# A change to a kernel

A Trainium2 kernel in Tile. Each change is traced through the code before it is run; then its result is given, and at the end why.

## The inputs

From the reference program:

~~~python
kernel_name = 'mk_gnn_ffn_d4_gnn_r32_202eb6'
~~~

The reference program's inputs, by name, type and shape:

~~~text
x: float32 [3125, 256]
src: int32 [50000]
dst: int32 [50000]
L0_gnn_W: float32 [256, 256]
L0_gnn_att_src: float32 [4, 64]
L0_gnn_att_dst: float32 [4, 64]
L0_gnn_bias: float32 [256]
L0_ffn_router_w: float32 [8, 256]
L0_ffn_w1: float32 [8, 256, 256]
L0_ffn_b1: float32 [8, 256]
L0_ffn_w2: float32 [8, 256, 256]
L0_ffn_b2: float32 [8, 256]
L1_gnn_W1: float32 [256, 256]
L1_gnn_a1_src: float32 [4, 64]
L1_gnn_a1_dst: float32 [4, 64]
L1_gnn_W2: float32 [256, 256]
L1_gnn_a2_src: float32 [1, 256]
L1_gnn_a2_dst: float32 [1, 256]
L1_ffn_U_i: float32 [256, 256]
L1_ffn_V_i: float32 [256, 256]
L1_ffn_b_i: float32 [256]
L1_ffn_U_f: float32 [256, 256]
L1_ffn_V_f: float32 [256, 256]
L1_ffn_b_f: float32 [256]
L1_ffn_U_c: float32 [256, 256]
L1_ffn_V_c: float32 [256, 256]
L1_ffn_b_c: float32 [256]
L1_ffn_U_o: float32 [256, 256]
L1_ffn_V_o: float32 [256, 256]
L1_ffn_b_o: float32 [256]
L2_gnn_W1: float32 [256, 256]
L2_gnn_b1: float32 [256]
L2_gnn_W2: float32 [256, 256]
L2_gnn_b2: float32 [256]
L2_gnn_W3: float32 [256, 256]
L2_gnn_b3: float32 [256]
L2_ffn_Wr: float32 [256, 8]
L2_ffn_br: float32 [8]
L2_ffn_ln_g: float32 [8, 256]
L2_ffn_ln_b: float32 [8, 256]
L2_ffn_W1: float32 [8, 256, 1024]
L2_ffn_b1: float32 [8, 1024]
L2_ffn_W2: float32 [8, 1024, 256]
L2_ffn_b2: float32 [8, 256]
L3_gnn_W: float32 [256, 256]
L3_ffn_Wg: float32 [256, 8]
L3_ffn_bg: float32 [8]
L3_ffn_W1: float32 [8, 256, 512]
L3_ffn_b1: float32 [8, 512]
L3_ffn_W2: float32 [8, 512, 256]
L3_ffn_b2: float32 [8, 256]
~~~

## The kernel

This version passes the check below. Parts that the changes do not touch are left out, as marked.

~~~python
from contextlib import ExitStack
import concourse.bass as bass
import concourse.tile as tile
from concourse import mybir
from concourse.ap import dram_disjoint_views
from concourse._compat import with_exitstack
from concourse.masks import make_identity
F32 = mybir.dt.float32
I32 = mybir.dt.int32
BF16 = mybir.dt.bfloat16
FP16 = mybir.dt.float16
AF = mybir.ActivationFunctionType
ALU = mybir.AluOpType
AX = mybir.AxisListType
PSUM = bass.MemoryType.PSUM
DRAM = bass.MemoryType.DRAM
P = 128
N = 3125
NT = 25
NP = NT * P
LAST = N - (NT - 1) * P
D = 256
KD = D // P
NH, HC = 4, 64
E = 8
EP, ET = 125, 400
DUMP = NP * NP
GRP = 5
WIN, HALF = 16, 100
CAP, RUN, PICK = 384, 32, 25
# ... lines 31 to 39 stand in the diff
FOUR = 4
SLOTS = (2 * N + E * (P - 1)) // P
PE_ONLY, SP_ONLY = (mybir.EngineType.PE,), (mybir.EngineType.SP,)
GROUPS, CHUNK = 2, 49
ROUNDS = 5
PARTS = 3
SKIP = 20
TOL = 2.0**-16
EPS = 1e-5
NEG = -1.0e30
TINY = 1e-25
def spans(width):
    return [(t, min(width, NT - t)) for t in range(0, NT, width)]
def even_spans(width, tiles=NT):
    count = -(-tiles // width)
    cuts = [-(-tiles * i // count) for i in range(count + 1)]
    return [(a, b - a) for a, b in zip(cuts, cuts[1:])]
class Net:
    def __init__(self, ctx, tc, w, out):
        self.tc, self.nc, self.w, self.out = tc, tc.nc, w, out
        nc = tc.nc
        const = ctx.enter_context(tc.tile_pool(name="const", bufs=1))
        dram = ctx.enter_context(tc.tile_pool(name="dram", bufs=1, space=DRAM))
        self.x = const.tile([P, NT, D], F32, name="x")
        self.ident = const.tile([P, P], F32, name="ident")
        make_identity(nc, self.ident)
        self.ones = const.tile([P, P], F32, name="ones")
        nc.vector.memset(self.ones, 1.0)
        self.expo = const.tile([P, NT], F32, name="expo")
        nc.vector.memset(self.expo, -0.5)
        self.flags = const.tile([1, 7], F32, name="flags")
        nc.vector.memset(self.flags, 0.0)
        self.deg = const.tile([P, NT], F32, name="deg")
        self.real = const.tile([P, NT], F32, name="real")
        nc.vector.memset(self.real, 1.0)
        nc.vector.tensor_reduce(self.real[:, NT - 1 :], self.ident[:, 0:LAST], AX.X, ALU.add)
        self.slots = dram.tile([E * EACH, D + 1], F32, name="slots")
        self.results = dram.tile([2 * NP + SLOTS * P, D], F32, name="results")
        self.after = const.tile([P, P], F32, name="after")
        nc.gpsimd.affine_select(
            out=self.after, in_=self.ones, compare_op=ALU.is_gt, fill=0.0, base=0,
            pattern=[[1, P]], channel_multiplier=-1,
        )
        self.from_ = const.tile([P, GROUPED, MANY], I32, name="from")
        self.within = const.tile([P, GROUPED, MANY], BF16, name="within")
        self.places = const.tile([P, GROUP], F32, name="places")
        nc.gpsimd.iota(
# ... lines 87 to 92 stand in the diff
        ]
        self.ct = dram.tile([DUMP + P, 1], F32, name="ct")
        self.ct16 = dram.tile([DUMP, 1], BF16, name="ct16")
        self.ident16 = const.tile([P, P], BF16, name="ident16")
        nc.vector.tensor_copy(self.ident16, self.ident)
        self.slot_views = dram_disjoint_views(self.slots, 8)
        self.result_views = dram_disjoint_views(self.results, 4)
        self.use_table(self.ct16)
    def use_table(self, of):
        self.ctm = of[0:DUMP, :].rearrange("(t p d) o -> p t (d o)", p=P, d=NP)
    def pool(self, ctx, name, bufs, **kw):
        if "space" not in kw:
            kw["reuse_waits"] = "tile"
        return ctx.enter_context(self.tc.tile_pool(name=name, bufs=bufs, **kw))
    def load(self, pool, name, shape, rearrange=None, **kw):
        t = pool.tile(shape, F32, name=name)
# ... lines 109 to 111 left out
    def load_matrix(self, pool, name, cols):
        return self.load(pool, name, [P, KD, cols], "(k p) o -> p k o", p=P)
    def load_row(self, pool, name, cols):
        t = pool.tile([P, cols], F32, name=name)
        self.nc.sync.dma_start(t, self.w[name].to_broadcast([P, cols]))
# ... lines 117 to 121 left out
        for t0 in range(0, NT - 1, 6):
# ... lines 123 to 164 left out
    def inverse_root(self, pool, to, var):
        nc, shape = self.nc, list(to.shape)
# ... lines 167 to 178 left out
        pt = psum.tile([P, KD, P], F32, name="tp", padded_shape=[P, 512 // P, P])
# ... lines 180 to 183 left out
    def in_line(self, turn, use, ahead=2):
# ... lines 185 to 193 left out
    def edges_by_window(self, ctx, c, keep):
        nc = self.nc
        psum = self.pool(ctx, "tabps", 2, space=PSUM)
        dram = self.pool(ctx, "tabdram", 1, space=DRAM)
        edges = self.w["edges"]
# ... lines 199 to 202 left out
        runs = dram.tile([RUNS, 2 * P], I32, name="runs")
# ... lines 204 to 206 left out
        def number(name, pattern, rows=P, to=None, channel=0):
            shape = [rows] + [size for step, size in pattern]
            t = c.tile(shape, F32, name=name)
            nc.gpsimd.iota(
                t, pattern=pattern, base=0, channel_multiplier=channel,
                allow_small_or_imprecise_dtypes=True,
# ... lines 213 to 215 left out
            short = to.tile(shape, FP16, name=name + "s")
# ... lines 217 to 219 left out
        base = number("base", [[WIN * HALF, 2]], HALF, channel=WIN)
# ... lines 221 to 229 left out
        three = [EP, 2 * HALF, ET // PICK]
# ... lines 231 to 235 left out
        some = c.tile([EP, 2 * HALF], F32, name="some")
        nc.vector.tensor_reduce(some, below, AX.X, ALU.add)
        row = c.tile([HALF, 3], I32, name="row")
# ... lines 239 to 246 left out
        two = GROUP // WIN
# ... lines 248 to 251 left out
        for m, cut in ((HALF, slice(0, 2)), (GROUPED, slice(2, 3))):
# ... lines 253 to 259 left out
        rows = c.tile([HALF, 3, MANY], I32, name="rows")
        for j in range(MANY):
# ... lines 262 to 264 left out
        return runs, rows, (base, base32), psum
    def edges_by_column(self, c, keep, after, runs, rows, bases, psum):
        nc = self.nc
        raw = c.tile([HALF, 2, CAP, 2], I32, name="raw")
        raw32 = c.tile([GROUPED, MANY * P, 2], I32, name="rawgroup")
        with self.tc.issue_after(self.last_pow):
            for i in range(2):
                for j in range(TILES):
                    nc.gpsimd.indirect_dma_start(
                        out=raw[:, i, j * P : (j + 1) * P].rearrange("p e c -> p (e c)"),
                        out_offset=None, in_=runs,
                        in_offset=bass.IndirectOffsetOnAxis(ap=rows[:, i, j : j + 1], axis=0),
                    )
            for j in range(MANY):
                nc.gpsimd.indirect_dma_start(
                    out=raw32[:, j * P : (j + 1) * P].rearrange("p e c -> p (e c)"),
                    out_offset=None, in_=runs,
                    in_offset=bass.IndirectOffsetOnAxis(
                        ap=rows[:GROUPED, 2, j : j + 1], axis=0
# ... lines 284 to 288 left out
    def numbers_by_group(self, c, keep, raw, base, psum):
        nc = self.nc
        sides = [GROUPED, MANY * P]
        source = c.tile(sides, F32, name="source")
        nc.vector.tensor_copy(source, raw[:, :, 0])
        nc.vector.tensor_scalar(source, source, 0.0, None, op0=ALU.max)
        rel = c.tile(sides, F32, name="relgroup")
        nc.vector.tensor_copy(rel, raw[:, :, 1])
        nc.vector.tensor_scalar(rel, rel, base, None, op0=ALU.subtract)
        inside = c.tile(sides, F32, name="insidegroup")
        nc.vector.tensor_scalar(inside, rel, 0.0, None, op0=ALU.is_ge)
        nc.vector.scalar_tensor_tensor(
            inside, rel, float(GROUP), inside, op0=ALU.is_lt, op1=ALU.mult
        )
        self.found = keep.tile([GROUPED, 1], F32, name="found")
# ... lines 304 to 309 stand in the diff
                nc.tensor.transpose(
                    pt[:, j * GROUPED : (j + 1) * GROUPED], of[:, j * P : (j + 1) * P],
                    self.ident[:GROUPED, :GROUPED],
                )
            nc.vector.tensor_copy(
                to, pt[:, : MANY * GROUPED].rearrange("p (j w) -> p w j", w=GROUPED)
            )
    def numbers_by_column(self, c, keep, raw, base, psum):
        nc = self.nc
        sides = [HALF, 2, CAP]
        part = c.tile(sides, I32, name="part")
        low = c.tile(sides, F32, name="low")
        nc.vector.tensor_scalar(part, raw[:, :, :, 0], P - 1, None, op0=ALU.bitwise_and)
        nc.vector.tensor_copy(low, part)
        high = c.tile(sides, F32, name="high")
        nc.vector.tensor_scalar(part, raw[:, :, :, 0], 7, None, op0=ALU.logical_shift_right)
        nc.vector.tensor_copy(high, part)
        rel = c.tile(sides, F32, name="rel")
        nc.vector.tensor_copy(rel, raw[:, :, :, 1])
        for i in range(2):
            nc.vector.tensor_scalar(
                rel[:, i], rel[:, i], base[:, i : i + 1], None, op0=ALU.subtract
            )
        inside = c.tile(sides, F32, name="inside")
        nc.vector.tensor_scalar(inside, rel, 0.0, None, op0=ALU.is_ge)
        nc.vector.scalar_tensor_tensor(
            inside, rel, float(WIN), inside, op0=ALU.is_lt, op1=ALU.mult
        )
        key = c.tile(sides, F32, name="key")
        nc.vector.scalar_tensor_tensor(key, high, float(WIN), rel, op0=ALU.mult, op1=ALU.add)
        for t in (key, rel):
            nc.vector.scalar_tensor_tensor(t, t, 1.0, inside, op0=ALU.add, op1=ALU.mult)
            nc.vector.tensor_scalar(t, t, -1.0, None, op0=ALU.add)
        turned = []
        for name, of in (("relt", rel), ("lowt", low), ("keyt", key)):
            to = keep.tile([P, 2 * HALF, TILES], FP16, name=name)
            for i in range(2):
                pt = psum.tile([P, 512], F32, name="tabp")
                for j in range(TILES):
                    nc.tensor.transpose(
                        pt[:, j * HALF : (j + 1) * HALF], of[:, i, j * P : (j + 1) * P],
                        self.ident[:HALF, :HALF],
                    )
                nc.scalar.copy(
# ... lines 354 to 356 left out
            turned.append(to)
        self.relt, self.lowt, self.keyt = turned
    def count_degrees(self, ctx, c):
        nc = self.nc
        relt = self.relt
        one = self.pool(ctx, "tabdeg", 1, space=PSUM)
# ... lines 363 to 367 left out
        quarter = HALF // 10
        four = [P, quarter, 2 * WIN, 2 * TILES]
        pairs = relt.rearrange("p (q two) j -> p q (two j)", two=2)
        def some(q0):
            hot = c.tile(four, BF16, name=f"same{q0 // quarter % 2}")
            nc.vector.tensor_tensor(
                hot, pairs[:, q0 : q0 + quarter].unsqueeze(2).to_broadcast(four),
                self.rows32.unsqueeze(1).to_broadcast(four), op=ALU.is_equal,
            )
            for q in range(q0, q0 + quarter):
                t, r = divmod(q, 4)
                for j in range(2 * TILES):
                    nc.tensor.matmul(
                        pd[r * 32 : (r + 1) * 32, t : t + 1], hot[:, q - q0, :, j], self.ones16,
                        start=(j == 0), stop=(j == 2 * TILES - 1), tile_position=(0, r * 32),
                    )
        def sums():
# ... lines 385 to 403 left out
            left = self.flags[:, 5:6]
# ... lines 405 to 411 left out
        for t0, n in spans(4):
            pr = psum.tile([P, 512], F32, name="tp")
# ... lines 414 to 432 left out
                cols = out.tile([P, NT, block * WIN], BF16, name="cols")
# ... lines 434 to 484 left out
            before = c.tile([P, P], F32, name="before")
# ... lines 486 to 524 left out
                    rel = wk.tile([EP, block], F32, name="rel")
# ... lines 526 to 536 left out
    def degrees(self, ctx, c, wk, di):
        nc = self.nc
        psum = self.pool(ctx, "degpsum", 1, space=PSUM)
        iota = c.tile([P, P], F32, name="iota")
# ... lines 541 to 545 left out
        parts = []
        for name, op, value in (
            ("tile", ALU.logical_shift_right, 7), ("row", ALU.bitwise_and, P - 1)
        ):
            nc.vector.tensor_scalar(half, di, value, None, op0=op)
            part = c.tile([EP, ET], F32, name=name)
# ... lines 552 to 555 left out
        for t0 in range(0, ET, eight):
            hot = []
            for part, size in zip(parts, (NT, P)):
                three = [EP, eight, size]
# ... lines 560 to 571 left out
    def table_columns(self, pool, t0, n, width, loops, few=GRP):
        nc = self.nc
        groups = []
        for s in range(0, NT, few):
# ... lines 576 to 580 left out
            for t in range(t0, t0 + n):
                if loops and s <= t < s + m:
                    own = c[:, t - s, (t - t0) * P : (t - t0 + 1) * P]
# ... lines 584 to 590 left out
    def parted(self, pool, to, src, t0, n):
        nc = self.nc
        for j in range(0, n, 2):
            m = min(2, n - j)
            high, mid, low = [to[:, t0 + j : t0 + j + m, i, :] for i in range(PARTS)]
            left = pool.tile([P, 2, D], F32, name="left")[:, :m, :]
# ... lines 597 to 601 left out
    def parts(hs, s):
# ... lines 603 to 605 left out
    def attention_weights(self, pool, name, att, nh):
        nc, width = self.nc, D // nh
        all_ = pool.tile([P, KD, nh * (width + 2)], F32, name=name + "x")
        wt = all_.rearrange("p k (h c) -> p k h c", h=nh)
        for k in range(KD):
            nc.sync.dma_start(
                wt[:, k, :, :width],
                self.w[name][k * P : (k + 1) * P, :].rearrange("p (h c) -> p h c", h=nh),
            )
        for i, a in enumerate(att):
            row = self.load_row(pool, a, D).rearrange("p (h c) -> p h c", h=nh)
            prod = pool.tile([P, KD, nh, width], F32, name=a + "prod")
            nc.vector.tensor_mul(
                prod, wt[:, :, :, :width], row.unsqueeze(1).to_broadcast([P, KD, nh, width])
            )
            nc.vector.tensor_reduce(wt[:, :, :, width + i], prod, AX.X, ALU.add)
        return all_
    def values(self, psum, xt, wt, hv, t):
        ph = psum.tile([P, 512], F32, name="tp")
        cols = wt.shape[-1]
        self.product(ph[:, :cols], xt, wt)
        self.nc.scalar.copy(hv[:, t].rearrange("p h c -> p (h c)"), ph[:, :cols])
    def prepare(self, pool, psum, name, nh, hv, rows):
        nc, width = self.nc, D // nh
        three = [P, NT, nh]
        sources, targets = hv[:, :, :, width], hv[:, :, :, width + 1]
        most = pool.tile([P, nh], F32, name=name + "most")
        nc.vector.tensor_reduce(most, sources.rearrange("p t h -> p h t"), AX.X, ALU.max)
        pt = psum.tile([P, 512], F32, name="tp")
        nc.tensor.transpose(pt[:nh, :P], most, self.ident)
        top = pool.tile([nh, 1], F32, name=name + "top")
        nc.vector.tensor_reduce(top, pt[:nh, :P], AX.X, ALU.max)
        diag = pool.tile([nh, nh], F32, name=name + "diag")
        nc.vector.tensor_scalar(diag, self.ident[:nh, :nh], top, None, op0=ALU.mult)
        pm = psum.tile([P, 512], F32, name="tp")
        nc.tensor.matmul(pm[:, :nh], self.ones[:nh, :], diag, start=True, stop=True)
        nc.vector.tensor_copy(most, pm[:, :nh])
        m = most.unsqueeze(1).to_broadcast(three)
        u = pool.tile(three, F32, name=name + "u")
        nc.vector.tensor_sub(u, m, sources)
        nc.vector.tensor_scalar(u, u, 0.0, None, op0=ALU.max)
        target = pool.tile(three, F32, name=name + "target")
        nc.vector.tensor_add(target, m, targets)
        small, source = sources, targets
        nc.scalar.activation(small, u, AF.Exp, scale=-0.2)
        nc.scalar.activation(source, u, AF.Exp, scale=-0.8)
        nc.scalar.activation(target, target, AF.Exp, scale=-0.8)
        nc.vector.tensor_scalar(target, target, 1.0, None, op0=ALU.min)
        for t0, n in spans(5):
            vals = hv[:, t0 : t0 + n, :, :width]
            nc.vector.tensor_mul(
                vals, vals,
                small[:, t0 : t0 + n, :].unsqueeze(3).to_broadcast([P, n, nh, width]),
            )
            self.put_rows(rows, hv.rearrange("p t h c -> p t (h c)")[:, t0 : t0 + n], t0, n)
# ... lines 661 to 676 stand in the diff
                nc.tensor.transpose(
                    pq[:, j * P : (j + 1) * P],
                    target[:, t0 + j, h : h + 1].to_broadcast([P, P]), self.ident,
                )
            nc.scalar.copy(q[:, h, : n * P], pq[:, : n * P])
        return q
    def sweep(self, ctx, name, nh, psum, hv, target, begin, step, finish, apart):
        nc = self.nc
        wide, two = 4, min(nh, 2)
        cpool = self.pool(ctx, name + "c", 4)
        qpool = self.pool(ctx, name + "q", 2)
        vpool = self.pool(ctx, name + "v", 5)
        def target_rows(t0, n):
            return self.target_rows(qpool, psum, target, t0, n, wide)
        chunks = even_spans(wide, apart.start)
        steps = 0
        q, rest = target_rows(*chunks[0]), []
        apart.rest = rest
        for i, (t0, n) in enumerate(chunks):
            w = n * P
            cols = self.table_columns(cpool, t0, n, wide * P, False)
            acc = begin(n)
            for s in range(NT):
                v = []
                for h in range(nh):
                    if h % two == 0:
                        pair = vpool.tile([P, two, wide * P], F32, name="v")
                    to = pair[:, h % two, :w]
                    nc.vector.scalar_tensor_tensor(
                        to, q[:, h, :w], hv[:, s, h, D // nh + 1 : D // nh + 2], cols[s],
# ... lines 707 to 711 left out
                apart.upto(steps / (apart.start * NT))
                for _ in range(apart.pace):
                    if rest and s > 0:
                        rest.pop(0)()
                if s == NT - 6 and i + 1 < len(chunks):
                    following = target_rows(*chunks[i + 1])
            rest += finish(t0, n, acc)
            q = following
        apart.upto(2)
        while rest:
            rest.pop(0)()
    def missed(self, pool, psum, name, den, need, flag):
        nc = self.nc
        nh = den.shape[-1]
        low = pool.tile([P, NT, nh], F32, name=name + "low")
        nc.vector.tensor_scalar(low, den, TINY, None, op0=ALU.is_gt)
        nc.vector.tensor_scalar(low, low, -1.0, 1.0, op0=ALU.mult, op1=ALU.add)
        nc.vector.tensor_mul(low, low, need.unsqueeze(2).to_broadcast([P, NT, nh]))
        count = pool.tile([P, 1], F32, name=name + "count")
        nc.vector.tensor_reduce(count, low, AX.XY, ALU.add)
        pc = psum.tile([P, 512], F32, name="tp")
        nc.tensor.matmul(pc[:1, :1], count, self.ones[:, 0:1], start=True, stop=True)
        nc.vector.tensor_copy(self.flags[:, flag : flag + 1], pc[:1, :1])
    def attend4(self, ctx, name, psum, hv, target, loops, need, flag, done, rows, times,
                ready=None):
        nc = self.nc
        nh = NH
        one = self.pool(ctx, name + "one", 1)
        two = self.pool(ctx, name + "two", 2)
        accp = self.pool(ctx, name + "acc", 1, space=PSUM)
        small, source = hv[:, :, :, HC], hv[:, :, :, HC + 1]
        dens = one.tile([P, NT, nh], F32, name=name + "dens")
        if loops:
            own = one.tile([P, NT, nh], F32, name=name + "own")
# ... lines 746 to 748 left out
        def begin(n):
            return [accp.tile([P, 512], F32, name=f"acc{i}") for i in range(3)]
# ... lines 751 to 772 left out
        def numbers(t, num, inv):
            if loops:
                mine = two.tile([P, nh, HC], F32, name="mine")
# ... lines 776 to 795 left out
                pd = psum.tile([P, 4, P], F32, name="tp")
# ... lines 797 to 801 left out
                pn = psum.tile([P, 512], F32, name="tp")
# ... lines 803 to 818 left out
    def attend1(self, ctx, name, psum, hv, need, flag, done, rows, times):
        nc = self.nc
        one = self.pool(ctx, name + "one", 1)
        two = self.pool(ctx, name + "two", 2)
        accp = self.pool(ctx, name + "acc", 5, space=PSUM)
        target = self.prepare(one, psum, name, 1, hv, rows)
        dens = one.tile([P, NT, 1], F32, name=name + "dens")
        def begin(n):
            return [accp.tile([P, 512], F32, name="acc") for j in range(n)]
# ... lines 828 to 850 left out
    def gnn0(self, experts):
        nc, x = self.nc, self.x
        with ExitStack() as ctx:
# ... lines 854 to 858 left out
            with ExitStack() as inner:
# ... lines 860 to 866 left out
                work = self.pool(early, "tabwork", 1)
                edges = self.edges_by_window(inner, work, keep)
                pw = self.pool(early, "g0projwork", 4)
                psum = self.pool(early, "g0projps", 4, space=PSUM)
# ... lines 871 to 885 left out
                self.edges_by_column(work, keep, xts["normed"], *edges)
                target = self.prepare(prep, psum, "g0a", NH, hv, self.scored[0])
                early.close()
                self.table(keep)
            experts.begin(ctx)
            for load in experts.open_weights(0):
                load()
            def done(t, num, inv):
                rows = wk.tile([P, NH, HC], F32, name="rows")
                for h in range(NH):
                    nc.scalar.mul(rows[:, h, :], num[:, h, :], inv[:, h : h + 1])
                r = rows.rearrange("p h c -> p (h c)")
                nc.vector.tensor_add(r, r, bias)
                grown = wk.tile([P, D], F32, name="grown")
                nc.scalar.activation(grown, r, AF.Exp)
                nc.scalar.activation(r, r, AF.Relu)
                nc.vector.tensor_add(x[:, t, :], x[:, t, :], r)
                nc.vector.scalar_tensor_tensor(
                    x[:, t, :], grown, 1.0, x[:, t, :], op0=ALU.min, op1=ALU.add
                )
            with ExitStack() as inner:
# ... lines 907 to 913 stand in the diff
        nc, x = self.nc, self.x
        with ExitStack() as ctx:
            c = self.pool(ctx, "g1const", 1)
            need = c.tile([P, NT], F32, name="need")
            nc.vector.tensor_scalar(need, self.deg, 1.0, None, op0=ALU.is_gt)
            hv2 = c.tile([P, NT, 1, D + 2], F32, name="g1bhv")
            wt2 = self.attention_weights(
                c, "L1_gnn_W2", [f"L1_gnn_a2_{side}" for side in ("src", "dst")], 1
            )
            with ExitStack() as first:
# ... lines 924 to 926 left out
                with ExitStack() as inner, self.tc.using_default_side("right"):
                    pc = self.pool(inner, "g1proj", 1)
                    pw = self.pool(inner, "g1projwork", 4)
                    psum = self.pool(inner, "g1projps", 6, space=PSUM)
# ... lines 931 to 941 left out
                psum = self.pool(first, "g1aps", 3, space=PSUM)
                def between(t, num, inv):
                    rows = wk.tile([P, NH, HC], F32, name="rows")
                    for h in range(NH):
                        nc.scalar.activation(
                            rows[:, h, :], num[:, h, :], AF.Relu, scale=inv[:, h : h + 1]
                        )
                    xt = wk.tile([P, KD, P], F32, name="ht")
                    return [
                        lambda: self.transposed(psum, xt, rows.rearrange("p h c -> p (h c)")),
                        lambda: self.values(psum, xt, wt2, hv2, t),
                    ]
# ... lines 954 to 960 stand in the diff
                    x[:, t, :], num, inv, x[:, t, :], op0=ALU.mult, op1=ALU.add
                )
            with ExitStack() as inner:
                psum = self.pool(inner, "g1bps", 2, space=PSUM)
                self.attend1(
                    inner, "g1b", psum, hv2, need, 3, done, self.scored[2],
                    (THIRD, 25.1, 16.0, 219.0, 1),
                )
    def project(self, pool, psum, xt, t, wt, att, nh, hv, scores):
        nc = self.nc
        ph = psum.tile([P, 512], F32, name="tp")
        self.product(ph[:, :D], xt, wt)
        vals = hv[:, t, :, 0:HC]
        nc.scalar.copy(vals, ph[:, :D].rearrange("p (h c) -> p h c", c=HC))
        a_src, a_src02, a_dst = scores
        for a, to in ((att[0], a_src), (att[1], a_dst)):
            prod = pool.tile([P, NH, HC], F32, name="prod")
            nc.vector.tensor_mul(prod, vals, a.rearrange("p (h c) -> p h c", c=HC))
            if nh == NH:
                nc.vector.tensor_reduce(to[:, t, :], prod, AX.X, ALU.add)
            else:
                nc.vector.tensor_reduce(to[:, t, :], prod, AX.XY, ALU.add)
        nc.vector.tensor_scalar(a_src02[:, t, :], a_src[:, t, :], -0.2, None, op0=ALU.mult)
    def attend(self, ctx, name, nh, loops, hv, scores, done):
        nc = self.nc
        a_src, a_src02, a_dst = scores
        wide = 3
        cw = wide * P
        cpool = self.pool(ctx, name + "c", 6)
        one = self.pool(ctx, name + "one", 1)
        two = self.pool(ctx, name + "two", 2)
        accp = self.pool(ctx, name + "acc", 1, space=PSUM)
        psum = self.pool(ctx, name + "ps", 3, space=PSUM)
        for t0, n in spans(wide):
            w = n * P
            cols = self.table_columns(cpool, t0, n, cw, loops)
            best = one.tile([P, nh, cw], F32, name="best")
            for s in range(NT):
                off = two.tile([P, cw], F32, name="off")
                nc.vector.tensor_scalar(
                    off[:, :w], cols[s], 0.0, NEG, op0=ALU.is_equal, op1=ALU.mult
# ... lines 1002 to 1010 left out
            top = one.tile([P, wide, nh], F32, name="top")
            for j in range(n):
                pt = psum.tile([P, nh, P], F32, name="tp", padded_shape=[P, NH, P])
# ... lines 1014 to 1028 left out
                    pt = psum.tile([P, 512], F32, name="tp")
# ... lines 1030 to 1062 left out
                pt = psum.tile([P, NH, HC + 1], F32, name="tp", padded_shape=[P, NH, P])
# ... lines 1064 to 1071 left out
                rows = two.tile([P, NH, HC], F32, name="rows")
# ... lines 1073 to 1149 left out
    def convolve(self, cpool, accp, loops, hs, done, apart=None):
        wide = 4
        dense = apart.start if apart else NT
        step = 0
        for t0, n in even_spans(wide, dense):
# ... lines 1155 to 1178 left out
    def convolve_rows(self, cpool, accp, loops, hs, done, ready, loads, apart=None):
        nc = self.nc
        wide = 2
        dense = apart.start if apart else NT
        step, waiting = 0, []
        def later(t0, n):
            for lag, piece in ready(t0, n):
                waiting.append((step + lag, piece))
            waiting.sort(key=lambda entry: entry[0])
        if apart:
            apart.later = later
        for t0 in range(0, dense, wide):
# ... lines 1191 to 1206 left out
            for s in range(NT):
# ... lines 1208 to 1217 left out
                while waiting and waiting[0][0] <= step:
                    waiting.pop(0)[1]()
# ... lines 1220 to 1226 left out
        for _, piece in loads + waiting:
            piece()
    def gcn(self, name, weights, biases, loops, experts, gather=True):
# ... lines 1230 to 1254 left out
                some = c.tile([P, NT], F32, name="some")
# ... lines 1256 to 1279 left out
                ph = psum.tile([P, 512], F32, name="tp")
# ... lines 1281 to 1294 left out
                    po = psum.tile([P, 512], F32, name="tp")
# ... lines 1296 to 1311 left out
                    pt = psum.tile([P, 512], F32, name="tp")
# ... lines 1313 to 1358 left out
    def recurrence(self, name, general=False):
        nc, x = self.nc, self.x
        Q, R, NG = 4, 32, 3
        J = D // Q
# ... lines 1363 to 1365 left out
        with ExitStack() as ctx:
# ... lines 1367 to 1412 left out
            with ExitStack() as inner:
# ... lines 1414 to 1425 left out
                def round_(begin=0):
# ... lines 1427 to 1447 left out
                    for s in range(begin, L):
                        for g in range(G):
# ... lines 1450 to 1466 left out
                            now = wk.tile([P, J], F32, name=f"cell{g}")
# ... lines 1468 to 1483 left out
                    for g in range(G):
                        for i, now in enumerate((h[g], cell[g])):
                            nc.vector.tensor_sub(moved[:, i, g, :], now, ends[:, i, g, :])
                            nc.vector.tensor_copy(ends[:, i, g, :], now)
# ... lines 1488 to 1491 left out
                nc.vector.tensor_reduce(last, self.ident[:, R - 1 :: R], AX.X, ALU.add)
# ... lines 1493 to 1499 left out
                count = wk.tile([P, 1], F32, name="count")
                nc.vector.tensor_reduce(count, moved, AX.XYZ, ALU.add)
                pc = pst.tile([P, 512], F32, name="pc")
                nc.tensor.matmul(pc[:1, :1], count, self.ones[:, 0:1], start=True, stop=True)
                nc.vector.tensor_copy(self.flags[:, 4:5], pc[:1, :1])
            with ExitStack() as inner:
# ... lines 1506 to 1512 left out
                psum = self.pool(inner, name + "outps", 4, space=PSUM)
                for t in range(NT):
                    po = psum.tile([P, 512], F32, name="po")
                    for k in range(KD):
                        nc.tensor.transpose(
                            po[:, k * P : (k + 1) * P], hall[:, k, t * P : (t + 1) * P], self.ident
                        )
                    xs = x[:, t, :].rearrange("p (q k r) -> p k q r", k=KD, r=R)
                    nc.vector.tensor_add(
                        xs, xs, po[:, :D].rearrange("p (k q r) -> p k q r", k=KD, r=R)
# ... lines 1523 to 1554 stand in the diff
    def upto(self, share):
# ... lines 1556 to 1590 stand in the diff
        for i, piece in enumerate(self.done(t, acc)):
            self.waiting.append((self.now + 4.0 * (i + 1), piece))
        self.waiting.sort(key=lambda entry: entry[0])
class Gathered:
    def __init__(self, net, places, rows, hs, loops, start, each, delay, whole, done):
        self.net, self.rows, self.hs, self.loops, self.done = net, rows, hs, loops, done
        self.pool, self.hots, self.psum = places
        self.start, self.each, self.delay, self.whole = start, each, delay, whole
        self.todo = [
            (t, g, j) for t in range(start, NT) for j in range(MANY) for g in range(QUAD)
        ]
        self.got, self.next = [], start
        self.fetch(BEHIND)
    @staticmethod
    def pools(net, ctx, name):
        return (
            net.pool(ctx, name + "edge", BEHIND), net.pool(ctx, name + "hot", 1),
            net.pool(ctx, name + "edgeacc", 1, space=PSUM),
        )
    def fetch(self, upto):
        for t, g, j in self.todo[len(self.got) : upto]:
            tile = self.pool.tile([P, D], F32, name="edge")
            index = self.net.from_[:, (t - APART) * QUAD + g, j : j + 1]
            self.net.nc.gpsimd.indirect_dma_start(
                out=tile, out_offset=None, in_=self.rows,
                in_offset=bass.IndirectOffsetOnAxis(ap=index, axis=0),
            )
            self.got.append(tile)
    def upto(self, share):
        while self.next < NT and (
            self.delay + (self.next + 1 - self.start) * self.each <= share * self.whole
# ... lines 1622 to 1624 left out
    def tile(self, t):
        net, nc = self.net, self.net.nc
        four = [P, QUAD * MANY, GROUP]
        hot = self.hots.tile(four, F32, name="hot")
        w = (t - APART) * QUAD
        within = net.within[:, w : w + QUAD, :].rearrange("p g j -> p (g j)")
        nc.vector.tensor_tensor(
            hot, within.unsqueeze(2).to_broadcast(four),
            net.places.unsqueeze(1).to_broadcast(four), op=ALU.is_equal,
        )
        acc = self.psum.tile([P, 512], F32, name="edgeacc")
        if self.loops:
            for i, part in enumerate(net.parts(self.hs, t)):
                nc.tensor.matmul(
                    acc[:, :D], net.unit(self.hs), part, start=(i == 0), stop=False,
                    skip_group_check=True,
                )
        base = (t - self.start) * QUAD * MANY
        for j in range(MANY):
            for g in range(QUAD):
                n = base + j * QUAD + g
                nc.tensor.matmul(
                    acc[g * GROUP : (g + 1) * GROUP, :D], hot[:, g * MANY + j, :], self.got[n],
                    start=(j == 0 and not self.loops), stop=(j == MANY - 1),
                    tile_position=(0, g * GROUP), skip_group_check=True,
                )
                self.fetch(n + 1 + BEHIND)
        self.done(t, acc[:, :D])
class Experts:
    def __init__(self, net, ctx, name, hid, router, w1, b1, w2, b2, bias=None, gain=None,
                 shift=None, keep_tokens=False, weighted=True, store=False,
                 few=2):
        self.net, self.nc, self.tc, self.name, self.hid = net, net.nc, net.tc, name, hid
        self.names = (w1, w2)
        self.own, self.keep, self.weighted, self.store = gain is not None, keep_tokens, weighted, store
        nc = self.nc
        self.ctx, self.few, self.mats = ctx, few, [None, None]
# ... lines 1662 to 1666 left out
        three = [P, NT, E]
# ... lines 1668 to 1673 left out
        self.upto = c.tile([P, E], F32, name="upto")
        nc.gpsimd.iota(
            self.first, pattern=[[EACH, E]], base=0, channel_multiplier=0,
            allow_small_or_imprecise_dtypes=True,
        )
        self.place = c.tile([P, 1], F32, name="place")
        nc.gpsimd.iota(
            self.place, pattern=[[0, 1]], base=0, channel_multiplier=1,
            allow_small_or_imprecise_dtypes=True,
        )
        self.rows_to = c.tile([P, NT, 2], F32, name="rowsto")
        nc.gpsimd.iota(
            self.rows_to, pattern=[[2 * P, NT], [1, 2]], base=0, channel_multiplier=2,
            allow_small_or_imprecise_dtypes=True,
# ... lines 1688 to 1697 left out
        for i, (each, base) in enumerate(((FOUR, 0), (P // FOUR, 0), (P // FOUR, P))):
            number = c.tile([P, E], F32, name=f"number{i}")
            nc.gpsimd.iota(
                number, pattern=[[-each, E]], base=base, channel_multiplier=1,
                allow_small_or_imprecise_dtypes=True,
# ... lines 1703 to 1718 left out
        self.earlier = c.tile([P, E, E], F32, name="earlier")
# ... lines 1720 to 1722 left out
    def begin(self, ctx):
        self.wk = self.net.pool(ctx, self.name + "front", 2)
        self.big = self.net.pool(ctx, self.name + "frontrows", 4 // self.few)
        self.nc.vector.tensor_copy(self.upto, self.first)
        self.sent = 0
    def open_weights(self, which):
        nc, size = self.nc, 2 * self.hid
# ... lines 1730 to 1755 left out
        nc, net, wk, x = self.nc, self.net, self.wk, self.net.x
# ... lines 1757 to 1759 left out
        got = {}
        def norm():
            rows = got["rows"] = self.big.tile([P, few, 2, D + 1], F32, name="rows")
# ... lines 1763 to 1778 left out
            pl = psum.tile([P, 512], F32, name="tp")
# ... lines 1780 to 1801 left out
            pr = psum.tile([P, 512], F32, name="tp")
# ... lines 1803 to 1822 left out
            nc.vector.tensor_copy(got["rows"][:, :n, :, D], self.rows_to[:, ts, :])
# ... lines 1824 to 1850 left out
                zeros = self.big.tile([P, few, 2, D + 1], F32, name="rows")
# ... lines 1852 to 1877 left out
        count = pool.tile([P, E], F32, name="count")
# ... lines 1879 to 1882 left out
        tiles = pool.tile([P, E], F32, name="tiles")
# ... lines 1884 to 1888 left out
        three = [P, SLOTS, E]
# ... lines 1890 to 1894 left out
        experts = pool.tile([P, E], F32, name="experts")
# ... lines 1896 to 1914 left out
        left = pool.tile([P, SLOTS], F32, name="left")
# ... lines 1916 to 1920 left out
        nc.vector.tensor_scalar(self.valid, left, self.place, None, op0=ALU.is_gt)
# ... lines 1922 to 1934 left out
        nc.vector.tensor_scalar(start, start, float(P), None, op0=ALU.mult)
# ... lines 1936 to 1943 left out
        three = [P, NT, E]
# ... lines 1945 to 1958 left out
            mine = pool.tile(three, F32, name="mine")
# ... lines 1960 to 1968 left out
        nc, net, tc, x = self.nc, self.net, self.tc, self.net.x
        hid = self.hid
        nhc = hid // P
        wide = min(hid, 512)
# ... lines 1973 to 2008 left out
                pt = psum.tile([P, 512], F32, name="tp")
# ... lines 2010 to 2022 left out
                to = st["to"] = wk.tile([P, 1], I32, name="to")
# ... lines 2024 to 2059 left out
                py = psy.tile([P, 512], F32, name="py")
# ... lines 2061 to 2073 left out
                pt = psum.tile([P, 512], F32, name="tp")
# ... lines 2075 to 2077 left out
                pb = psum.tile([P, 512], F32, name="tp")
# ... lines 2079 to 2089 left out
                got = rp.tile([P, 3, 2, D], F32, name="got")
# ... lines 2091 to 2160 left out
    net = Net(ctx, tc, w, out)
# ... lines 2162 to 2196 left out
    for name, parts in (
        ("f0", ["L0_ffn_b1"]), ("f2", ["L2_ffn_b1", "L2_ffn_ln_g", "L2_ffn_ln_b"]),
        ("f3", ["L3_ffn_b1"]),
    ):
# ... lines 2201 to 2203 left out
    for part, to in (("U", "lstm_u"), ("V", "lstm_v"), ("b", "lstm_b")):
        gate = [a[f"L1_ffn_{part}_{g}"].reshape(-1, *quarters) for g in gates]
        a[to] = np.stack(gate, axis=2)
    edges = np.stack([a["src"], a["dst"]], axis=1)
    more = (RUNS - 1) * RUN + P - len(edges)
# ... lines 2209 to 2228 left out
~~~

## The check

Each version is built for the chip and then run in the instruction-level simulator with its race detector on. The run must end, and the outputs must be finite and agree with the reference within bounds. A version can fail by a data race, a semaphore race, a deadlock, NaN or inf, wrong values, a read of memory that it has not written, or a refusal by the build. The simulator fills memory that was never written with NaN and refuses most reads of bytes that still belong to an earlier tile. Tile gives a tile its slot at its first write; tiles of one tag take their slots in the order in which the code first writes them, while other ready work may be reordered; a deadlock over slots is found when the kernel is built.

## Change 1, to the kernel above

~~~diff
--- before.py
+++ after.py
@@ -31,9 +31,10 @@
 TILES = CAP // P
 GROUP, MANY = 32, 5
 QUAD = P // GROUP
-APART = 8
-FIRST, SECOND, THIRD, CONV = APART, 12, 17, 19
+APART = 12
+FIRST, SECOND, THIRD, CONV = 12, 12, 17, 19
 GROUPED = (NT - APART) * QUAD
+AHEAD = 6
 BEHIND = 20
 RUNS = -(-(EP * ET // RUN + 1 + (MANY - 1) * (P // RUN)) // 16) * 16
 EACH = NP + P
@@ -87,6 +88,13 @@
             self.places, pattern=[[1, GROUP]], base=0, channel_multiplier=0,
             allow_small_or_imprecise_dtypes=True,
         )
+        self.within32 = const.tile([P, 1], F32, name="within32")
+        for g in range(QUAD):
+            nc.gpsimd.iota(
+                self.within32[g * GROUP : (g + 1) * GROUP, :], pattern=[[0, 1]], base=0,
+                channel_multiplier=1, allow_small_or_imprecise_dtypes=True,
+            )
+        self.turned = dram.tile([GROUPED * GROUP, MANY * P], BF16, name="turned")
         self.rows = [dram.tile([NP, D], F32, name=f"rows{i}") for i in range(4)]
         self.scored = [
             dram.tile([NP, D + 2 * nh], F32, name=f"scored{i}") for i, nh in enumerate((NH, NH, 1))
@@ -304,6 +312,12 @@
         nc.vector.tensor_reduce(self.found, inside, AX.X, ALU.add)
         nc.vector.scalar_tensor_tensor(rel, rel, 1.0, inside, op0=ALU.add, op1=ALU.mult)
         nc.vector.tensor_scalar(rel, rel, -1.0, None, op0=ALU.add)
+        short = c.tile(sides, BF16, name="short")
+        nc.vector.tensor_copy(short, rel)
+        nc.sync.dma_start(
+            self.turned.rearrange("(w r) e -> w r e", r=GROUP),
+            short.unsqueeze(1).to_broadcast([GROUPED, GROUP, MANY * P]),
+        )
         for of, to in ((source, self.from_), (rel, self.within)):
             pt = psum.tile([P, 512], F32, name="tabp")
             for j in range(MANY):
@@ -661,16 +675,7 @@
         return target
     def target_rows(self, pool, psum, target, t0, n, wide):
         nc, nh = self.nc, target.shape[-1]
-        q = pool.tile([P, nh, wide * P], F32, name=f"q{wide}")
-        if n == 1:
-            pq = psum.tile([P, 512], F32, name="tp")
-            for h in range(nh):
-                nc.tensor.transpose(
-                    pq[:, h * P : (h + 1) * P], target[:, t0, h : h + 1].to_broadcast([P, P]),
-                    self.ident,
-                )
-            nc.scalar.copy(q[:, :, :P], pq[:, : nh * P].rearrange("p (h d) -> p h d", h=nh))
-            return q
+        q = pool.tile([P, nh, wide * P], F32, name="q")
         for h in range(nh):
             pq = psum.tile([P, 512], F32, name="tp")
             for j in range(n):
@@ -907,7 +912,7 @@
                 psum = self.pool(inner, "g0aps", 3, space=PSUM)
                 self.attend4(
                     inner, "g0a", psum, hv, target, True, self.real, 1, done, self.scored[0],
-                    (FIRST, 28.8, -24.0, 500.0, 2), experts.front,
+                    (FIRST, 30.0, -24.0, 420.0, 2), experts.front,
                 )
                 experts.plan(self.pool(inner, "g0plan", 1))
     def gnn1(self):
@@ -954,7 +959,7 @@
                 target = self.prepare(c1, psum, "g1a", NH, hv1, self.scored[1])
                 self.attend4(
                     first, "g1a", psum, hv1, target, False, need, 2, between, self.scored[1],
-                    (SECOND, 25.1, 16.0, 380.0, 1),
+                    (SECOND, 25.1, 16.0, 355.0, 1),
                 )
             def done(t, num, inv):
                 nc.vector.scalar_tensor_tensor(
@@ -1523,32 +1528,46 @@
                     )
 class GatheredAttention:
     def __init__(self, net, ctx, name, psum, rows, target, times, done):
-        self.net, self.rows, self.target, self.done, self.psum = net, rows, target, done, psum
+        self.net, self.rows, self.done, self.psum = net, rows, done, psum
         self.start, each, delay, self.whole, self.pace = times
-        self.nh = target.shape[-1]
-        self.edges = net.pool(ctx, name + "edge", 5)
+        self.nh = nh = target.shape[-1]
+        self.edges = net.pool(ctx, name + "edge", AHEAD)
         self.work = net.pool(ctx, name + "edgework", 2)
-        self.qs = net.pool(ctx, name + "edgeq", 1)
-        self.accp = net.pool(ctx, name + "edgeacc", 2 if self.nh > 1 else 1, space=PSUM)
-        self.got, self.waiting = [], []
+        self.accp = net.pool(ctx, name + "edgeacc", 2 if nh > 1 else 1, space=PSUM)
+        one = net.pool(ctx, name + "edgeone", 1)
+        self.parts = one.tile([P, NT, PARTS, nh], BF16, name="factors")
+        left = one.tile([P, NT, nh], F32, name="left")
+        high, mid, low = [self.parts[:, :, i, :] for i in range(PARTS)]
+        nc = net.nc
+        nc.vector.tensor_copy(high, target)
+        nc.vector.tensor_sub(left, target, high)
+        nc.vector.tensor_copy(mid, left)
+        nc.vector.tensor_sub(low, left, mid)
+        self.got, self.columns, self.waiting = [], {}, []
         for t in range(self.start, NT):
             now, state = delay + (t - self.start) * each, {}
-            for g in range(QUAD):
+            for j in range(MANY):
                 self.waiting.append(
-                    (now + (g + 1) / QUAD * each,
-                     lambda t=t, g=g, state=state: self.group(t, g, state))
+                    (now + (j + 1) / MANY * each,
+                     lambda t=t, j=j, state=state: self.some(t, j, state))
                 )
             self.waiting.append((now + each + 6.0, lambda t=t, state=state: self.end(t, state)))
         self.waiting.sort(key=lambda entry: entry[0])
-        self.fetch(5)
+        self.fetch(AHEAD)
     def fetch(self, upto):
         nc, nh = self.net.nc, self.nh
-        for n in range(len(self.got), min(upto, (NT - self.start) * QUAD)):
-            tile = self.edges.tile([P, MANY, D + 2 * nh], F32, name="edge")
-            for j in range(MANY):
-                index = self.net.from_[:, (self.start - APART) * QUAD + n, j : j + 1]
+        for n in range(len(self.got), min(upto, (NT - self.start) * MANY)):
+            t, j = self.start + n // MANY, n % MANY
+            if j == 0:
+                to = self.columns[t] = self.work.tile([P, MANY * P], BF16, name="columns")
+                nc.sync.dma_start(
+                    to, self.net.turned[(t - APART) * P : (t - APART + 1) * P, :]
+                )
+            tile = self.edges.tile([P, QUAD, D + 2 * nh], F32, name="edge")
+            for g in range(QUAD):
+                index = self.net.from_[:, (t - APART) * QUAD + g, j : j + 1]
                 nc.gpsimd.indirect_dma_start(
-                    out=tile[:, j, :], out_offset=None, in_=self.rows,
+                    out=tile[:, g, :], out_offset=None, in_=self.rows,
                     in_offset=bass.IndirectOffsetOnAxis(ap=index, axis=0),
                 )
             self.got.append(tile)
@@ -1556,35 +1575,62 @@
         self.now = share * self.whole
         while self.waiting and self.waiting[0][0] <= self.now:
             self.waiting.pop(0)[1]()
-    def group(self, t, g, state):
-        net, nc, nh, width = self.net, self.net.nc, self.nh, D // self.nh
-        if g == 0:
-            state["q"] = net.target_rows(self.qs, self.psum, self.target, t, 1, 1)
-            state["acc"] = self.accp.tile([P, 512], F32, name="edgeacc")
-        n = (t - self.start) * QUAD + g
-        rows = self.got[n].rearrange("p j (h c) -> p j h c", h=nh)
-        three, four = [P, MANY, GROUP], [P, MANY, nh, GROUP]
-        hot = self.work.tile(three, F32, name="hot")
+    def begin(self, t, state):
+        net, nc, nh, work = self.net, self.net.nc, self.nh, self.work
+        four = [P, QUAD * MANY, GROUP]
+        hot = state["hot"] = work.tile(four, F32, name="hot")
+        w = (t - APART) * QUAD
+        within = net.within[:, w : w + QUAD, :].rearrange("p g j -> p (g j)")
         nc.vector.tensor_tensor(
-            hot, net.within[:, (t - APART) * QUAD + g, :].unsqueeze(2).to_broadcast(three),
-            net.places.unsqueeze(1).to_broadcast(three), op=ALU.is_equal,
-        )
-        m = self.work.tile(four, F32, name="weight")
-        nc.vector.tensor_tensor(
-            m, state["q"][:, :, g * GROUP : (g + 1) * GROUP].unsqueeze(1).to_broadcast(four),
-            rows[:, :, :, width + 1].unsqueeze(3).to_broadcast(four), op=ALU.max,
-        )
-        nc.vector.tensor_mul(m, m, hot.unsqueeze(2).to_broadcast(four))
+            hot, within.unsqueeze(2).to_broadcast(four),
+            net.places.unsqueeze(1).to_broadcast(four), op=ALU.is_equal,
+        )
+        columns = self.columns.pop(t)
+        nc.vector.tensor_scalar(columns, columns, net.within32, None, op0=ALU.is_equal)
+        pq = self.psum.tile([P, 512], F32, name="tp")
+        size = PARTS * nh
         for j in range(MANY):
-            for h in range(nh):
-                at = h * (width + 2)
+            for g in range(QUAD):
+                at, mine = (j * QUAD + g) * size, slice(g * GROUP, (g + 1) * GROUP)
                 nc.tensor.matmul(
-                    state["acc"][g * GROUP : (g + 1) * GROUP, at : at + width + 1],
-                    m[:, j, h, :], rows[:, j, h, : width + 1],
-                    start=(j == 0 and h == 0), stop=(j == MANY - 1),
-                    tile_position=(0, g * GROUP), skip_group_check=True,
-                )
-        self.fetch(n + 1 + 5)
+                    pq[:, at : at + size], columns[mine, j * P : (j + 1) * P],
+                    self.parts[mine, t].rearrange("p i h -> p (i h)"), start=True, stop=True,
+                    tile_position=(g * GROUP, 0), skip_group_check=True,
+                )
+        factor = state["factor"] = work.tile([P, MANY, QUAD, nh], F32, name="factor")
+        nc.vector.tensor_reduce(
+            factor.rearrange("p j g h -> p (j g) h"),
+            pq[:, : MANY * QUAD * size].rearrange("p (e i h) -> p e h i", i=PARTS, h=nh),
+            AX.X, ALU.add,
+        )
+        state["acc"] = self.accp.tile([P, 512], F32, name="edgeacc")
+    def some(self, t, j, state):
+        nc, nh, width = self.net.nc, self.nh, D // self.nh
+        if j == 0:
+            self.begin(t, state)
+        n = (t - self.start) * MANY + j
+        rows = self.got[n].rearrange("p g (h c) -> p g h c", h=nh)
+        factor = state["factor"][:, j]
+        nc.vector.tensor_max(factor, factor, rows[:, :, :, width + 1])
+        if j % 2:
+            for g in range(QUAD):
+                for h in range(nh):
+                    part = rows[:, g, h, : width + 1]
+                    nc.scalar.mul(part, part, factor[:, g, h : h + 1])
+        else:
+            part = rows[:, :, :, : width + 1]
+            nc.vector.tensor_mul(
+                part, part, factor.unsqueeze(3).to_broadcast([P, QUAD, nh, width + 1])
+            )
+        cols = nh * (width + 2)
+        for g in range(QUAD):
+            nc.tensor.matmul(
+                state["acc"][g * GROUP : (g + 1) * GROUP, :cols],
+                state["hot"][:, g * MANY + j, :], self.got[n][:, g, :],
+                start=(j == 0), stop=(j == MANY - 1), tile_position=(0, g * GROUP),
+                skip_group_check=True,
+            )
+        self.fetch(n + 1 + AHEAD)
     def end(self, t, state):
         nh = self.nh
         acc = state["acc"][:, : D + 2 * nh].rearrange("p (h c) -> p h c", h=nh)
~~~

### Trace

1. The diff, in order.
 - Constants: APART 8→12, FIRST still equal to APART, GROUPED 68→52, AHEAD = 6.
 - Net: `within32` [128,1] F32 by four iotas; DRAM `turned` [1664, 640] BF16.
 - `numbers_by_group`: `short` BF16 [52, 640], and one sync DMA into `turned`.
 - `target_rows`: the n == 1 branch goes, and the tag becomes "q".
 - `times` of g0a and g1a.
 - `GatheredAttention.__init__`: pool "edgeq" goes; "edgeone" comes with `factors` and `left`; pieces run per j, not per g.
 - `fetch`: `columns` loads, and `edge` becomes [P, 4, D+2nh].
 - `begin` and `some` replace `group`: `hot`, `columns`, `pq`, `factor`, `acc`.

2. Do the constants agree? (25−12)·4 = 52 groups. The transposes fill 5·52 = 260 columns of `pt`, under 512. `from_` is indexed by (t−12)·4+g, from 0 at t=12 to 51 at t=24; starts 12, 12, 17 and 19 are all at least APART, so no index is negative. Dense chunks for start 12 are `even_spans(4, 12)` = three of 4. For 17 the cuts are 0,3,6,10,13,17, none wider than 4 and none of width 1. The dropped branch has no caller left, since `sweep` passes n of 3 or 4. The lines that form rows for the GROUPED windows are left out.

3. Who writes `within32`? Slice g covers partitions 32g to 32g+31, and the iota with base 0 and multiplier 1 gives 0..31 within each. All 128 rows are written before use.

4. Does `turned` have the layout its reader expects? The source `short` is [52, 1→32, 640] with a repeated source, and destination row is w·32+r. At t=12 the load takes rows 0..127, and partition 32g+r holds group g's 640 values. At t=24 it takes rows 1536..1663, the last ones. Values are −1..31, exact in BF16. The writing DMA and the reading DMA touch a tile of a DRAM pool, whose dependence Tile tracks. Writer and reader agree.

5. Can the fetch ring stall? Initially `fetch(6)` issues n=0..5, which takes `columns` for t=start and start+1, the two slots of "edgework". After n=4, `fetch(11)` issues n=10, the third `columns`; `begin` of the first t has already issued all 20 matmuls on the first. Edge tile n+6 replaces tile n, and `fetch(n+1+AHEAD)` stands after n's last matmul. At the end min() caps at (25−start)·5. `columns.pop(t)` finds its entry, because j=0 of t was fetched at least six pieces earlier. No stall here.

6. Does the single accumulator of attend1 lock? There each=25.1, so `begin(t+1)` comes at now+25.1+5.02 = now+30.12, before `end(t)` at now+31.1. Formerly the next group came at 31.375, after the end. With one "edgeacc" slot, the first matmul into acc(t+1) needs acc(t) released, while its reading code stands later. The reader in `end` needs only acc(t), not acc(t+1), and other ready work may pass the blocked matmul, so the printed lines show no cycle. The body of attend1's gathered `done` is left out. This remains a possible stall, not a shown one. For g0a the tie at now+36 meets two slots and is harmless.

7. Is the arithmetic right? `columns` becomes one-hot of r per edge. The matmul with K=32, M=128 and N=PARTS·nh=12 gives, for edge e, the three BF16 parts of target; summing them restores about 24 bits. `pq` uses 20·12 = 240 columns, and the reduce over i yields [P, 20, nh] in (j g) order, matching `factor`. For rel = −1 the factor is 0, max takes the row's own number, and `hot` is zero there, so nothing is added. Scaling rows by the factor before the product with `hot` equals the old weight max(q, source)·hot. The extra column width+1 in `acc` is finite. `start=(j == 0)` per g clears its own quadrant only. Values agree.

8. Are the operands legal? `tensor_scalar` takes a BF16 tile with an F32 [P,1] scalar in SBUF; `tensor_reduce` has one PSUM input; `scalar.mul` works in place on SBUF. Row tiles start at 0, 32, 64 and 96, the allowed positions. Space: per partition the pools held 26400 + 6400 + 2048 bytes in g0a; now they hold 25344 + 8320 + 1000, slightly less. `short` adds 1280 bytes to a pool whose total cannot be formed.

9. What orders the 20 matmuls into `pq`? The loop is
 `for j in range(MANY):` / `for g in range(QUAD):` with `pq[:, at : at + size]` and `tile_position=(g * GROUP, 0)`.
 j=0: g=0 writes columns 0..11 from row tile 0; g=1 writes 12..23 from row tile 32; g=2 writes 24..35 from 64; g=3 writes 36..47 from 96. Middle, j=2, g=0: columns 96..107. Last, j=4, g=3: columns 228..239. Each writes all 128 partitions, hence all four quadrants, of one 2 KiB bank, as `pq` is [P, 512] F32.
 Question: do disjoint columns or PE queue order save this? The Trainium skill's PSUM page states that a collision goes by bank and quadrant, not by address, and that TensorE writes from different row tiles must not reach one bank at the same time, software being responsible for the order. The Trainium skill's TensorE page states that matmuls on distinct row groups run concurrently, starting about 4 ns apart; finishing in issue order does not keep their writes apart.
 Each pair of neighbours (g, g+1) is in distinct row groups with no read between them, since the `tensor_reduce` follows all 20. Between two TensorE instructions Tile puts queue order only, and across row tiles that is not enough. The four share one `pq` rather than a bank each, so no line separates them.

10. Are the other tiled matmuls alike? The product into `acc` uses `tile_position=(0, g * GROUP)`: column tiles, K=128, each in its own quadrant. That differs from step 9, and different column tiles may share a bank.

11. Weighing: the row-tile writes into one `pq` bank occur in the first `begin` of g0a and on every t after it, on every schedule. The attend1 accumulator order of step 6 is only possible. Layout, values and ring counts close. The forecast is a PSUM bank conflict among the factor matmuls; the remaining doubt is whether the simulator's detector models concurrent row tiles.

Verdict before the run: it fails with a data race (chance of passing: 27 in 100).

### Result

The version failed with a data race.

~~~text
PsumBankConflict: PSUM bank conflict (core 0): PE WRITE(tp_2638) and the earlier PE WRITE(tp_2638) both use PSUM bank 2, partitions 0-31, and nothing orders them: the earlier instruction is PE instruction #2267 and engine PE is only synchronized with PE instructions through #2261. PSUM collision: two Tensor Engine matmuls from different row tiles (stationary operands at SBUF partitions 0 and 32, tiling mode 32x128) write the same PSUM bank quadrant (partitions 0-127 and 0-127) without ordering. The PE array runs different row tiles of one tiling mode concurrently; on trn2 this is NRT error 1004 (PSUM_COLLISION) at 4 or more fp32 columns per matmul and silently wrong sums at 1-2 columns.
Prior Instruction I-2639 :  PE Matmult wait:S[Activation_49]>=221 out=[dt.float32@tp_2638_set:[[512, 128], [1, 12]]] in=[dt.bfloat16@factors_2486_set+144:[[300, 32], [1, 12]], dt.bfloat16@columns_2492_set:[[640, 32], [1, 128]]] start_tensor_calc=True stop_tensor_calc=True tile_size=(32, 128) tile_position=(0, 0) ldweights=False 
Current Instruction I-2640 :  PE Matmult out=[dt.float32@tp_2638_set+12:[[512, 128], [1, 12]]] in=[dt.bfloat16@factors_2486_set+9744:[[300, 32], [1, 12]], dt.bfloat16@columns_2492_set+20480:[[640, 32], [1, 128]]] start_tensor_calc=True stop_tensor_calc=True tile_size=(32, 128) tile_position=(32, 0) ldweights=False 
~~~

## Trying a fix

Step 9 found this fault. Message: `tp_2638` is `pq`; I-2639 and I-2640 are the j=0 factor matmuls of g=0 and g=1, from row tiles 0 and 32, in one bank. Each row tile needs its own PSUM tile, reduced before its slot is reused.

~~~diff
--- before.py
+++ after.py
@@ -1588,9 +1588,11 @@
         columns = self.columns.pop(t)
         nc.vector.tensor_scalar(columns, columns, net.within32, None, op0=ALU.is_equal)
-        pq = self.psum.tile([P, 512], F32, name="tp")
         size = PARTS * nh
-        for j in range(MANY):
-            for g in range(QUAD):
-                at, mine = (j * QUAD + g) * size, slice(g * GROUP, (g + 1) * GROUP)
+        factor = state["factor"] = work.tile([P, MANY, QUAD, nh], F32, name="factor")
+        for g in range(QUAD):
+            mine = slice(g * GROUP, (g + 1) * GROUP)
+            pq = self.psum.tile([P, 512], F32, name="tp")
+            for j in range(MANY):
+                at = j * size
                 nc.tensor.matmul(
                     pq[:, at : at + size], columns[mine, j * P : (j + 1) * P],
@@ -1598,10 +1600,9 @@
                     tile_position=(g * GROUP, 0), skip_group_check=True,
                 )
-        factor = state["factor"] = work.tile([P, MANY, QUAD, nh], F32, name="factor")
-        nc.vector.tensor_reduce(
-            factor.rearrange("p j g h -> p (j g) h"),
-            pq[:, : MANY * QUAD * size].rearrange("p (e i h) -> p e h i", i=PARTS, h=nh),
-            AX.X, ALU.add,
-        )
+            nc.vector.tensor_reduce(
+                factor[:, :, g],
+                pq[:, : MANY * size].rearrange("p (j i h) -> p j h i", i=PARTS, h=nh),
+                AX.X, ALU.add,
+            )
         state["acc"] = self.accp.tile([P, 512], F32, name="edgeacc")
     def some(self, t, j, state):
~~~

Each bank now takes five matmuls of one row tile. The next user of its slot waits for the reduce, which waited for those matmuls. Pools of three or two "tp" slots suffice, because each `pq` is released by its own reduce; no space is added. The single accumulator slot in attend1 already got through the build, though more "tp" turns change the schedule. Faults after the first `begin` could still be hidden, so some doubt remains. Chance of passing: 84 in 100.

The patched version passed the check.

The run confirms the repair: the row tiles write separate `pq` tiles, so the patch cures the fault; it was not run on a chip. One reduce becomes four, and the row tiles give up part of their overlap: with three "tp" slots g=3, and with two already g=2, waits for an earlier reduce. Both hunks were tested together. The column-tiled product into `acc` needs no such change.

## Why change 1 failed

The rule comes from the message and from the Trainium skill's PSUM page: TensorE writes from different row tiles must not reach one bank × quadrant together. Both give error 1004 at 4 or more columns, so with the 12 columns here a chip would be expected to end with that error (not run). Before the change, `group` had only column tiles, `tile_position=(0, g * GROUP)`, each writing its own quadrant, and took the factors from `state["q"]` without row tiles.

The trace in hindsight. The forecast was right, and step 9 decided it. Step 5 is slightly false: "at least six pieces earlier" does not hold for n=0 and n=5, which `self.fetch(AHEAD)` issues before any piece runs, so zero and five pieces ahead; its conclusion stands. Step 2 gives wrong cuts for 17: `-(-tiles * i // count)` rounds up, so they are 0, 4, 7, 11, 14 and 17; the widths are still 3 or 4, and its conclusion stands. Step 11's doubt whether the detector models concurrent row tiles is settled: it does. Step 6's possible stall rests on the left-out `done` of attend1; the patched version keeps the single `edgeacc` slot there and the same `times`, and no deadlock was found in it. Step 2 leaves unseen the lines forming rows for the windows.

To carry over. When a change adds matmuls with a nonzero row in `tile_position`, check whether matmuls from different row tiles write one PSUM bank × quadrant with no wait between them; disjoint columns and TensorE queue order do not separate them.
